# A change to a kernel

A Trainium2 kernel in Tile for eight cores. Each change is traced through the code before it is run; then its result is given, and at the end why.

## The reference

~~~python
import numpy as np
import jax
import jax.numpy as jnp
def _softmax(x, axis=-1):
    return jax.nn.softmax(x, axis=axis)
def _gelu(x):
    return jax.nn.gelu(x, approximate=True)
def _silu(x):
    return jax.nn.silu(x)
def _sigmoid(x):
    return jax.nn.sigmoid(x)
def _layernorm(x, axis=-1, eps=1e-05):
    m = jnp.mean(x, axis=axis, keepdims=True)
    v = jnp.var(x, axis=axis, keepdims=True)
    return (x - m) / jnp.sqrt(v + eps)
def _scatter_add(tgt, idx, src, axis=0):
    return tgt.at[idx].add(src)
def _segment_sum(src, seg, n):
    return jax.ops.segment_sum(src, seg, n)
kernel_name = 'mk_recurrent_d1_jaxref_r4_e8a0e9'
def setup_float32(seed: int=0):
    np.random.seed(seed)
    _w = jnp.asarray
    def _L0_attn_setup():
        import jax, jax.numpy as jnp
        import numpy as np
        N_HEAD = 16
        WINDOW = 128
        CAUSAL = False
        def _window_attention(x, w_in, b_in, w_out, b_out):
            B, T, D = x.shape
            H = N_HEAD
            hd = D // H
            scale = 1.0 / jnp.sqrt(jnp.float32(hd))
            qkv = jnp.einsum('btd,ed->bte', x, w_in) + b_in
            q, k, v = jnp.split(qkv, 3, axis=-1)
            q = q.reshape(B, T, H, hd).transpose(0, 2, 1, 3)
            k = k.reshape(B, T, H, hd).transpose(0, 2, 1, 3)
            v = v.reshape(B, T, H, hd).transpose(0, 2, 1, 3)
            scores = jnp.einsum('bhqd,bhkd->bhqk', q, k) * scale
            idx = jnp.arange(T)
            diff = idx[:, None] - idx[None, :]
            if CAUSAL:
                allowed = (diff >= 0) & (diff <= WINDOW)
            else:
                allowed = jnp.abs(diff) <= WINDOW
            NEG = jnp.float32(-1e+30)
            scores = jnp.where(allowed[None, None, :, :], scores, NEG)
            attn = jax.nn.softmax(scores, axis=-1)
            ctx = jnp.einsum('bhqk,bhkd->bhqd', attn, v)
            ctx = ctx.transpose(0, 2, 1, 3).reshape(B, T, D)
            out = jnp.einsum('btd,ed->bte', ctx, w_out) + b_out
            return x + out
        key = jax.random.key(0)
        ks = jax.random.split(key, 5)
        B, T, D = (1, 1024, 256)
        x = jax.random.normal(ks[0], (B, T, D), dtype=jnp.float32)
        w_in = jax.random.normal(ks[1], (3 * D, D), dtype=jnp.float32) * 0.02
        b_in = jax.random.normal(ks[2], (3 * D,), dtype=jnp.float32) * 0.02
        w_out = jax.random.normal(ks[3], (D, D), dtype=jnp.float32) * 0.02
        b_out = jax.random.normal(ks[4], (D,), dtype=jnp.float32) * 0.02
        return {'x': x, 'w_in': w_in, 'b_in': b_in, 'w_out': w_out, 'b_out': b_out}
    _L0_attn_in = _L0_attn_setup()
    def _L0_ffn_setup():
        import jax, jax.numpy as jnp
        import numpy as np
        B, S, H, I, E = (2, 1024, 256, 128, 8)
        key = jax.random.key(0)
        ks = jax.random.split(key, 5)
        scale_h = 1.0 / np.sqrt(H)
        scale_i = 1.0 / np.sqrt(I)
        return {'hidden_states': jax.random.normal(ks[0], (B, S, H), dtype=jnp.float32), 'gate_w': jax.random.normal(ks[1], (E, H), dtype=jnp.float32) * scale_h, 'w_gate': jax.random.normal(ks[2], (E, I, H), dtype=jnp.float32) * scale_h, 'w_up': jax.random.normal(ks[3], (E, I, H), dtype=jnp.float32) * scale_h, 'w_down': jax.random.normal(ks[4], (E, H, I), dtype=jnp.float32) * scale_i}
    _L0_ffn_in = _L0_ffn_setup()
    _d = {'L0_attn_x': _L0_attn_in['x'], 'L0_attn_w_in': _L0_attn_in['w_in'], 'L0_attn_b_in': _L0_attn_in['b_in'], 'L0_attn_w_out': _L0_attn_in['w_out'], 'L0_attn_b_out': _L0_attn_in['b_out'], 'L0_ffn_gate_w': _L0_ffn_in['gate_w'], 'L0_ffn_w_gate': _L0_ffn_in['w_gate'], 'L0_ffn_w_up': _L0_ffn_in['w_up'], 'L0_ffn_w_down': _L0_ffn_in['w_down']}
    _x0 = _d['L0_attn_x']
    _d['L0_attn_x'] = jax.random.normal(jax.random.fold_in(jax.random.key(0), 1), (16, 512, 256), dtype=_x0.dtype)
    del _x0
    return _d
def reference_float32(L0_attn_x, L0_attn_w_in, L0_attn_b_in, L0_attn_w_out, L0_attn_b_out, L0_ffn_gate_w, L0_ffn_w_gate, L0_ffn_w_up, L0_ffn_w_down):
    def _L0_attn_ref(x, w_in, b_in, w_out, b_out):
        import jax, jax.numpy as jnp
        import numpy as np
        N_HEAD = 16
        WINDOW = 128
        CAUSAL = False
        def _window_attention(x, w_in, b_in, w_out, b_out):
            B, T, D = x.shape
            H = N_HEAD
            hd = D // H
            scale = 1.0 / jnp.sqrt(jnp.float32(hd))
            qkv = jnp.einsum('btd,ed->bte', x, w_in) + b_in
            q, k, v = jnp.split(qkv, 3, axis=-1)
            q = q.reshape(B, T, H, hd).transpose(0, 2, 1, 3)
            k = k.reshape(B, T, H, hd).transpose(0, 2, 1, 3)
            v = v.reshape(B, T, H, hd).transpose(0, 2, 1, 3)
            scores = jnp.einsum('bhqd,bhkd->bhqk', q, k) * scale
            idx = jnp.arange(T)
            diff = idx[:, None] - idx[None, :]
            if CAUSAL:
                allowed = (diff >= 0) & (diff <= WINDOW)
            else:
                allowed = jnp.abs(diff) <= WINDOW
            NEG = jnp.float32(-1e+30)
            scores = jnp.where(allowed[None, None, :, :], scores, NEG)
            attn = jax.nn.softmax(scores, axis=-1)
            ctx = jnp.einsum('bhqk,bhkd->bhqd', attn, v)
            ctx = ctx.transpose(0, 2, 1, 3).reshape(B, T, D)
            out = jnp.einsum('btd,ed->bte', ctx, w_out) + b_out
            return x + out
        return _window_attention(x, w_in, b_in, w_out, b_out)
    def _L0_ffn_ref(hidden_states, gate_w, w_gate, w_up, w_down):
        import jax, jax.numpy as jnp
        import numpy as np
        B, S, H, I, E = (2, 1024, 256, 128, 8)
        b, s, h = hidden_states.shape
        x = hidden_states.reshape(-1, h)
        logits = x @ gate_w.T
        top_v = jnp.max(logits, axis=-1)
        sel = jnp.argmax(logits, axis=-1)
        rw = jax.nn.sigmoid(top_v)
        out = jnp.zeros_like(x)
        n_exp = gate_w.shape[0]
        for e in range(n_exp):
            mask = (sel == e).astype(x.dtype)
            xs = x * (rw * mask)[:, None]
            g = xs @ w_gate[e].T
            u = xs @ w_up[e].T
            out = out + u * jax.nn.silu(g) @ w_down[e].T
        return out.reshape(b, s, h)
    x = L0_attn_x
    xn = _layernorm(x, axis=-1)
    s = _L0_attn_ref(xn, L0_attn_w_in, L0_attn_b_in, L0_attn_w_out, L0_attn_b_out)
    g = _silu(_L0_ffn_ref(xn, L0_ffn_gate_w, L0_ffn_w_gate, L0_ffn_w_up, L0_ffn_w_down))
    x = x + s * g
    return x
_drawn_inputs = setup_float32
def setup_float32(seed=0):
    import zlib
    import numpy as np
    out = dict(_drawn_inputs(seed))
    spreads = {}
    factors = {'L0_attn_w_in': 8.0, 'L0_attn_b_in': 8.0, 'L0_attn_w_out': 8.0, 'L0_attn_b_out': 8.0}
    for name, (base, spread) in spreads.items():
        noise = np.random.default_rng([zlib.crc32(name.encode()), seed]).standard_normal(out[name].shape)
        drawn = base * np.exp(spread * noise) if base else spread * noise
        out[name] = jnp.asarray(drawn.astype(out[name].dtype))
    for name, factor in factors.items():
        out[name] = (out[name] * factor).astype(out[name].dtype)
    return out
def setup_inputs():
    return {k: jnp.asarray(v).astype(jnp.bfloat16) for k, v in setup_float32(0).items()}
def reference(**inputs):
    out = reference_float32(**{k: v.astype(jnp.float32) for k, v in inputs.items()})
    return jax.tree.map(lambda v: v.astype(jnp.bfloat16), out)
~~~

## The kernel

This version passes the check below.

~~~python
from concourse import mybir, masks, bass
from concourse.libnrt import get_dma_mask_from_physical, logical_to_physical_core_id, PhysicalAddress
CORE = ("core_a", "core_b", "hbm")
BF = mybir.dt.bfloat16
F32 = mybir.dt.float32
ALU = mybir.AluOpType
ACT = mybir.ActivationFunctionType
AX = mybir.AxisListType
SYNC = mybir.DependencyInfo(mybir.DependencyClass.Sync, mybir.DependencyReason.DATA)
NT = 15
def input_shard_spec():
    return {"L0_attn_x": (CORE, None, None), "L0_ffn_w_gate": (CORE, None, None),
            "L0_ffn_w_up": (CORE, None, None), "L0_ffn_w_down": (CORE, None, None)}
def kernel(tc, ins, outs):
    nc = tc.nc
    x, out = ins["L0_attn_x"], outs[0]
    xv = x.rearrange("b (t p) d -> p (b t) d", p=128)
    ov = out.rearrange("(r b) (t p) d -> p r (b t) d", p=128, b=2)
    from contextlib import ExitStack
    with ExitStack() as es:
        const = es.enter_context(tc.sbuf_pool(name="const", bufs=1))
        work = es.enter_context(tc.sbuf_pool(name="work", bufs=2))
        ppool = es.enter_context(tc.sbuf_pool(name="pp", bufs=4))
        psA = es.enter_context(tc.psum_pool(name="psA", bufs=2))
        psB = es.enter_context(tc.psum_pool(name="psB", bufs=2))
        psM = es.enter_context(tc.psum_pool(name="psM", bufs=2))
        xs = const.tile([128, 8, 256], BF, name="xs")
        win_n = const.tile([128, 6, 256], BF, name="win_n")
        wiv = ins["L0_attn_w_in"].rearrange("(e p) d -> p e d", p=128)
        gw_n = const.tile([8, 256], BF, name="gw_n")
        we_n = const.tile([128, 6, 128], BF, name="we_n")
        wout_n = const.tile([128, 2, 256], BF, name="wout_n")
        bq_n = const.tile([128, 2], BF, name="bq_n")
        bv_n = const.tile([128, 2], BF, name="bv_n")
        bo_n = const.tile([1, 256], BF, name="bo_n")
        nc.sync.dma_start(out=xs[:, 0:2, :], in_=xv[:, 0:2, :])
        nc.scalar.dma_start(out=win_n[:, 0:4, :], in_=wiv[:, 0:4, :])
        nc.sync.dma_start(out=xs[:, 2:4, :], in_=xv[:, 2:4, :])
        nc.scalar.dma_start(out=bq_n[:], in_=ins["L0_attn_b_in"][0:256].rearrange("(e p) -> p e", p=128))
        nc.sync.dma_start(out=xs[:, 4:8, :], in_=xv[:, 4:8, :])
        nc.scalar.dma_start(out=gw_n[:], in_=ins["L0_ffn_gate_w"][:, :])
        nc.sync.dma_start(out=we_n[:, 0:2, :], in_=ins["L0_ffn_w_gate"].rearrange("o i (k d) -> i (o k) d", k=2))
        nc.scalar.dma_start(out=we_n[:, 2:4, :], in_=ins["L0_ffn_w_up"].rearrange("o i (k d) -> i (o k) d", k=2))
        nc.sync.dma_start(out=we_n[:, 4:6, :], in_=ins["L0_ffn_w_down"].rearrange("o (k p) i -> p (o k) i", p=128))
        nc.sync.dma_start(out=win_n[:, 4:6, :], in_=wiv[:, 4:6, :])
        nc.sync.dma_start(out=wout_n[:], in_=ins["L0_attn_w_out"].rearrange("(e p) d -> p e d", p=128))
        nc.sync.dma_start(out=bv_n[:], in_=ins["L0_attn_b_in"][512:768].rearrange("(e p) -> p e", p=128))
        nc.sync.dma_start(out=bo_n[:], in_=ins["L0_attn_b_out"].rearrange("(o d) -> o d", o=1))
        ident = const.tile([128, 128], BF, name="ident")
        masks.make_identity(nc, ident[:])
        shift = const.tile([128, 1], F32, name="shift")
        nc.vector.memset(shift[:], -64.0)
        ones = const.tile([128, 128], BF, name="ones")
        nc.vector.memset(ones[:], 1.0)
        mE = const.tile([128, 2], F32, name="mE")
        it = const.tile([128, 8], F32, name="it")
        nc.gpsimd.iota(it[:], [[1, 8]], base=-8, channel_multiplier=0, allow_small_or_imprecise_dtypes=True)
        pidx = const.tile([128, 1], mybir.dt.int32, name="pidx")
        nc.gpsimd.iota(pidx[:], [[0, 1]], base=0, channel_multiplier=1)
        par = const.tile([128, 1], mybir.dt.int32, name="par")
        nc.vector.tensor_scalar(par[:], pidx[:], 4, 1, ALU.logical_shift_right, ALU.bitwise_and)
        nc.vector.tensor_copy(mE[:, 1:2], par[:])
        nc.vector.tensor_scalar(mE[:, 0:1], mE[:, 1:2], -1.0, 1.0, ALU.mult, ALU.add)
        keep = const.tile([128, 2, 128], BF, name="keep")
        nc.gpsimd.affine_select(keep[:, 0, :], ones[:], pattern=[[1, 128]], compare_op=ALU.is_ge, fill=0.0, base=0, channel_multiplier=-1)
        nc.gpsimd.affine_select(keep[:, 1, :], ones[:], pattern=[[-1, 128]], compare_op=ALU.is_ge, fill=0.0, base=0, channel_multiplier=1)
        utri = const.tile([128, 128], BF, name="utri")
        nc.gpsimd.affine_select(utri[:], ones[:], pattern=[[1, 128]], compare_op=ALU.is_gt, fill=0.0, base=0, channel_multiplier=-1)
        k128 = const.tile([128, 8], F32, name="k128")
        nc.gpsimd.iota(k128[:], [[128, 8]], base=0, channel_multiplier=0, allow_small_or_imprecise_dtypes=True)
        jidx = const.tile([128, NT], F32, name="jidx")
        nc.gpsimd.iota(jidx[:], [[1, NT]], base=0, channel_multiplier=0, allow_small_or_imprecise_dtypes=True)
        ltri = const.tile([128, 8, 8], F32, name="ltri")
        nc.gpsimd.memset(ltri[:], 1.0)
        nc.gpsimd.affine_select(ltri[:], ltri[:], pattern=[[1, 8], [-1, 8]], compare_op=ALU.is_gt, fill=0.0, base=0, channel_multiplier=0)
        xd = nc.dram_tensor("xd", [NT * 128, 256], BF)
        yd = nc.dram_tensor("yd", [NT * 128, 256], BF)
        zt = const.tile([128, 256], BF, name="zt")
        nc.gpsimd.memset(zt[:], 0.0)
        zero_xd = nc.gpsimd.dma_start(out=xd.rearrange("(j p) d -> p j d", p=128), in_=zt[:].unsqueeze(1).to_broadcast([128, NT, 256]))
        front = [0]
        def wtile(shape, dt):
            front[0] += 1
            if front[0] % 2 and "moe" not in stored:
                return psM.tile(shape, dt, tag="w", name="wm")
            return psB.tile(shape, dt, tag="w", name="wb")
        stored = {}
        def evac(dst, src):
            nc.vector.tensor_copy(dst, src)
        stats = const.tile([128, 8, 6], F32, name="stats")
        mv = const.tile([128, 8, 2], F32, name="mv")
        rstd = const.tile([128, 8], F32, name="rstd")
        ve = const.tile([128, 8], F32, name="ve")
        mh = const.tile([128, 8], F32, name="mh")
        nc.vector.memset(mh[:], -0.5)
        xn = const.tile([128, 8, 256], BF, name="xn")
        xT = const.tile([128, 2, 8, 128], BF, name="xT")
        xnT = const.tile([128, 2, 8, 128], BF, name="xnT")
        def tposes(dst, src, p, copy):
            ps = wtile([128, 2, 2, 128], BF)
            for j in range(2):
                for dk in range(2):
                    nc.tensor.transpose(ps[:, dk, j, :], src[:, 2 * p + j, dk * 128:(dk + 1) * 128], ident[:])
            copy(dst[:, :, 2 * p:2 * p + 2, :], ps[:])
        def stats_of(p):
            ts = slice(2 * p, 2 * p + 2)
            for t in range(2 * p, 2 * p + 2):
                nc.vector.bn_stats(stats[:, t, :], xs[:, t, :])
            for t in range(2 * p, 2 * p + 2):
                nc.vector.bn_aggr(mv[:, t, :], stats[:, t, :])
            nc.vector.tensor_scalar(ve[:, ts], mv[:, ts, 1], 1e-5, None, ALU.add)
            nc.gpsimd.tensor_tensor(rstd[:, ts], ve[:, ts], mh[:, ts], ALU.pow)
        def normalise(p):
            for t in range(2 * p, 2 * p + 2):
                nc.vector.tensor_scalar(xn[:, t, :], xs[:, t, :], mv[:, t, 0:1], rstd[:, t:t + 1], ALU.subtract, ALU.mult)
        def norm(p):
            if p < 2:
                normalise(p)
            tposes(xnT, xn, p, evac)
        def norm_w(t):
            if t in (4, 6):
                normalise(t // 2)
            xweight(t)
        winT = const.tile([128, 2, 6, 128], BF, name="winT")
        woT = const.tile([128, 2, 2, 128], BF, name="woT")
        bq = const.tile([128, 2], F32, name="bq")
        qT = const.tile([128, 2, 1024], BF, name="qT")
        kX = const.tile([128, 2, 2, 1024], BF, name="kX")
        v1 = const.tile([128, 8, 16, 17], BF, name="v1")
        nc.gpsimd.memset(v1[:, :, :, 16:17], 1.0)
        co = const.tile([1, 256], BF, name="co")
        def win_qk():
            ps = wtile([128, 2, 4, 128], BF)
            for e in (0, 2, 1, 3):
                for dk in range(2):
                    nc.tensor.transpose(ps[:, dk, e, :], win_n[:, e, dk * 128:(dk + 1) * 128], ident[:])
            nc.scalar.copy(winT[:, :, 0:4, :], ps[:])
        def win_vo():
            ps = wtile([128, 2, 4, 128], BF)
            for e in range(2):
                for dk in range(2):
                    nc.tensor.transpose(ps[:, dk, e, :], win_n[:, 4 + e, dk * 128:(dk + 1) * 128], ident[:])
                    nc.tensor.transpose(ps[:, dk, 2 + e, :], wout_n[:, e, dk * 128:(dk + 1) * 128], ident[:])
            evac(winT[:, :, 4:6, :], ps[:, :, 0:2, :])
            evac(woT[:], ps[:, :, 2:4, :])
        kfull = const.tile([128, 2, 1024], BF, name="kfull")
        def qk(p, et):
            sl = slice(256 * p, 256 * p + 256)
            xr = lambda dk: xnT[:, dk, 2 * p:2 * p + 2, :]
            ps = wtile([128, 256], F32)
            for dk in range(2):
                nc.tensor.matmul(ps[:], winT[:, dk, 2 + et, :], xr(dk), start=dk == 0, stop=dk == 1)
            pq = wtile([128, 256], F32)
            for dk in range(2):
                nc.tensor.matmul(pq[:], winT[:, dk, et, :], xr(dk), start=dk == 0, stop=dk == 1)
            if p < 2:
                nc.scalar.activation(qT[:, et, sl], pq[:], ACT.Identity, bias=bq[:, et:et + 1])
                nc.vector.tensor_scalar(kX[:, 0, et, sl], ps[:], mE[:, 0:1], None, ALU.mult)
                nc.vector.tensor_scalar(kX[:, 1, et, sl], ps[:], mE[:, 1:2], None, ALU.mult)
            else:
                nc.vector.tensor_copy(kfull[:, et, sl], ps[:])
                nc.gpsimd.tensor_scalar(kX[:, 0, et, sl], kfull[:, et, sl], mE[:, 0:1], None, ALU.mult)
                nc.gpsimd.tensor_scalar(kX[:, 1, et, sl], kfull[:, et, sl], mE[:, 1:2], None, ALU.mult)
                nc.vector.tensor_scalar(qT[:, et, sl], pq[:], bq[:, et:et + 1], None, ALU.add)
        def vproj(p):
            t = 2 * p
            ps = wtile([128, 2, 256], F32)
            for j in range(2):
                for dk in range(2):
                    nc.tensor.matmul(ps[:, j, :], xnT[:, dk, t + j, :], winT[:, dk, 4:6, :], start=dk == 0, stop=dk == 1)
            evac(v1[:, t:t + 2, :, 0:16], ps[:].rearrange("p j (h c) -> p j h c", c=16))
        def co_row():
            ps = wtile([1, 256], F32)
            for dk in range(2):
                nc.tensor.matmul(ps[:], bv_n[:, dk:dk + 1], woT[:, dk, :, :], start=dk == 0, stop=False)
            nc.tensor.matmul(ps[:], ones[0:1, 0:1], bo_n[:], start=False, stop=True)
            nc.vector.tensor_copy(co[:], ps[:])
        xw = const.tile([128, 8, 256], BF, name="xw")
        rw = const.tile([128, 8], F32, name="rw")
        slot = const.tile([128, 8], mybir.dt.uint32, name="slot")
        eid = const.tile([128, NT], mybir.dt.int32, name="eid")
        R8 = [128, 8, 8]
        gwT = const.tile([128, 2, 8], BF, name="gwT")
        def gw_t():
            psg = wtile([128, 2, 8], BF)
            for dk in range(2):
                nc.tensor.transpose(psg[:, dk, :], gw_n[:, dk * 128:(dk + 1) * 128], ident[0:8, 0:8])
            evac(gwT[:], psg[:])
        def routing():
            lg = wtile([128, 9, 8], F32)
            for t in range(8):
                for dk in range(2):
                    nc.tensor.matmul(lg[:, t, :], xT[:, dk, t, :], gwT[:, dk, :], start=dk == 0, stop=dk == 1)
            for dk in range(2):
                nc.tensor.matmul(lg[:, 8, :], ones[:], gwT[:, dk, :], start=dk == 0, stop=dk == 1)
            G = const.tile([128, 8], F32, name="G")
            nc.vector.tensor_copy(G[:], lg[:, 8, :])
            yield 500
            L = const.tile(R8, F32, name="L")
            nc.vector.tensor_tensor(L[:], G[:].unsqueeze(1).to_broadcast(R8), mv[:, :, 0:1].to_broadcast(R8), ALU.mult)
            nc.vector.tensor_tensor(L[:], lg[:, 0:8, :], L[:], ALU.subtract)
            top = const.tile([128, 8], F32, name="top")
            nc.vector.tensor_reduce(top[:], L[:], AX.X, ALU.max)
            eq = const.tile(R8, F32, name="eq")
            nc.vector.tensor_tensor(eq[:], L[:], top[:].unsqueeze(2).to_broadcast(R8), ALU.is_equal)
            nc.vector.tensor_tensor(eq[:], eq[:], it[:].unsqueeze(1).to_broadcast(R8), ALU.mult)
            first = const.tile([128, 8], F32, name="first")
            nc.vector.tensor_reduce(first[:], eq[:], AX.X, ALU.min)
            oh = const.tile(R8, BF, name="oh")
            nc.vector.tensor_tensor(oh[:], it[:].unsqueeze(1).to_broadcast(R8), first[:].unsqueeze(2).to_broadcast(R8), ALU.is_equal)
            yield 0
            rk = wtile([128, 9, 8], F32)
            nc.tensor.matmul(rk[:, 0:8, :], utri[:], oh[:], start=True, stop=False, skip_group_check=True)
            for t in range(8):
                if t == 0:
                    nc.tensor.matmul(rk[:, 8, :], ones[:], oh[:, 0, :], start=False, stop=False, skip_group_check=True)
                    nc.tensor.matmul(rk[:, 1:8, :], ones[:], oh[:, 0:1, :].to_broadcast([128, 7, 8]), start=False, stop=False, skip_group_check=True)
                else:
                    nc.tensor.matmul(rk[:, t + 1:9, :], ones[:], oh[:, t:t + 1, :].to_broadcast([128, 8 - t, 8]), start=False, stop=t == 7, skip_group_check=True)
            yield 400
            z = const.tile([128, 8], F32, name="z")
            nc.vector.tensor_tensor(z[:], top[:], rstd[:], ALU.mult)
            nc.scalar.activation(rw[:], z[:], ACT.Tanh, scale=0.5)
            nc.vector.tensor_scalar(rw[:], rw[:], 0.5, 0.5, ALU.mult, ALU.add)
            yield 0
            tot = const.tile([128, 8], F32, name="tot")
            nc.vector.tensor_copy(tot[:], rk[:, 8, :])
            tmp = const.tile(R8, F32, name="tmp")
            nc.vector.tensor_tensor(tmp[:], tot[:].unsqueeze(2).to_broadcast(R8), k128[:].unsqueeze(1).to_broadcast(R8), ALU.is_gt)
            ce = const.tile([128, 8], F32, name="ce")
            nc.vector.tensor_reduce(ce[:], tmp[:], AX.X, ALU.add)
            nc.vector.tensor_tensor(tmp[:], ltri[:], ce[:].unsqueeze(1).to_broadcast(R8), ALU.mult)
            be = const.tile([128, 8], F32, name="be")
            nc.vector.tensor_reduce(be[:], tmp[:], AX.X, ALU.add)
            b128 = const.tile([128, 8], F32, name="b128")
            nc.vector.tensor_scalar(b128[:], be[:], 128.0, None, ALU.mult)
            tmp2 = const.tile(R8, F32, name="tmp2")
            nc.vector.tensor_tensor(tmp2[:], rk[:, 0:8, :], b128[:].unsqueeze(1).to_broadcast(R8), ALU.add)
            nc.vector.tensor_tensor(tmp2[:], tmp2[:], oh[:], ALU.mult)
            sf = const.tile([128, 8], F32, name="sf")
            nc.vector.tensor_reduce(sf[:], tmp2[:], AX.X, ALU.add)
            nc.vector.tensor_copy(slot[:], sf[:])
            nc.vector.tensor_tensor(be[:], be[:], ce[:], ALU.add)
            R15 = [128, NT, 8]
            tmp3 = const.tile(R15, F32, name="tmp3")
            nc.vector.tensor_tensor(tmp3[:], jidx[:].unsqueeze(2).to_broadcast(R15), be[:].unsqueeze(1).to_broadcast(R15), ALU.is_ge)
            ef = const.tile([128, NT], F32, name="ef")
            nc.vector.tensor_reduce(ef[:], tmp3[:], AX.X, ALU.add)
            nc.vector.tensor_scalar(eid[:], ef[:], 7.0, None, ALU.min)
        scat = []
        def xweight(t):
            nc.vector.tensor_scalar(xw[:, t, :], xn[:, t, :], rw[:, t:t + 1], None, ALU.mult)
        def scatter(t):
            i = nc.gpsimd.indirect_dma_start(out=xd[:, :], out_offset=bass.IndirectOffsetOnAxis(ap=slot[:, t:t + 1], axis=0), in_=xw[:, t, :], in_offset=None)
            for p in scat:
                tc.declare_no_dep(i.ins, p.ins.name, reason="slots are unique")
            scat.append(i)
        wmine = const.tile([128, 768], BF, name="wmine")
        wall = const.tile([128, 8, 768], BF, name="wall")
        def wexp():
            ps = wtile([128, 6, 128], BF)
            for i in range(6):
                nc.tensor.transpose(ps[:, i, :], we_n[:, i, :], ident[:])
            evac(wmine[:].rearrange("p (i c) -> p i c", c=128), ps[:])
            with tc.collective(replica_groups=[list(range(8))], shared_outs=[wall[:]], sems=1) as cc:
                cc.remote_dma_broadcast_einops(wall[:], wmine[:], remote_sem=cc.sems[0], repeat="R p f -> S p R f")
                cc.wait_inc(cc.sems[0], 16, acquire=[wall[:]])
            stored['wexp'] = 1
        xsrt = const.tile([128, NT, 256], BF, name="xsrt")
        ysil = const.tile([128, NT, 256], BF, name="ysil")
        gt = const.tile([128, 8, 256], BF, name="gt")
        groups = [(0, 4), (4, 8), (8, 12), (12, 15)]
        regs = {}
        def moe_load():
            for g0, g1 in groups:
                ld = nc.sync.dma_start(out=xsrt[:, g0:g1, :], in_=xd[g0 * 128:g1 * 128, :].rearrange("(j p) d -> p j d", p=128))
                for p in scat:
                    tc.add_manual_dep(ld.ins, p.ins.name, SYNC, reason="sorted rows")
            _, vals = nc.values_load_multi_w_load_instructions(eid[0:1, 0:NT], engines=[mybir.EngineType.PE], min_val=0, max_val=7,
                                                               skip_runtime_bounds_check_because="clamped to 0..7 above")
            for j in range(NT):
                regs[j] = vals[j]
        def moe(gi):
            g0, g1 = groups[gi]
            n = g1 - g0
            ps = psM.tile([128, 2, 4, 128], BF, tag="w")
            for j in range(n):
                for dk in range(2):
                    nc.tensor.transpose(ps[:, dk, j, :], xsrt[:, g0 + j, dk * 128:(dk + 1) * 128], ident[:])
            xsT = work.tile([128, 2, 4, 128], BF, tag="xsT")
            evac(xsT[:, :, 0:n, :], ps[:, :, 0:n, :])
            yield 900
            gp = psM.tile([128, 4, 128], F32, tag="w")
            up = psM.tile([128, 4, 128], F32, tag="w")
            for j in range(n):
                yield 450
                for i, dst in enumerate((gp, up)):
                    for dk in range(2):
                        o = 256 * i + 128 * dk
                        nc.tensor.matmul(dst[:, j, :], wall[:, bass.ds(regs[g0 + j], 1), o:o + 128], xsT[:, dk, j, :], start=dk == 0, stop=dk == 1)
            yield 450
            th = work.tile([128, 4, 128], F32, tag="th")
            nc.scalar.activation(th[:, 0:n, :], gp[:, 0:n, :], ACT.Tanh, scale=0.5)
            hh = work.tile([128, 4, 128], BF, tag="hh")
            nc.vector.scalar_tensor_tensor(th[:, 0:n, :], th[:, 0:n, :], 1.0, gp[:, 0:n, :], ALU.add, ALU.mult)
            nc.vector.tensor_tensor(hh[:, 0:n, :], th[:, 0:n, :], up[:, 0:n, :], ALU.mult)
            yield 600
            yield 500
            for j0 in range(0, n, 2):
                m = min(2, n - j0)
                yp = psM.tile([128, 2, 256], F32, tag="w")
                for j in range(m):
                    nc.tensor.matmul(yp[:, j, :], hh[:, j0 + j, :], wall[:, bass.ds(regs[g0 + j0 + j], 1), 512:768], start=True, stop=True)
                yield 500
                ty = work.tile([128, 2, 256], F32, tag="ty")
                nc.scalar.activation(ty[:, 0:m, :], yp[:, 0:m, :], ACT.Tanh, scale=0.25)
                nc.vector.scalar_tensor_tensor(ysil[:, g0 + j0:g0 + j0 + m, :], ty[:, 0:m, :], 1.0, yp[:, 0:m, :], ALU.add, ALU.mult)
            nc.sync.dma_start(out=yd[g0 * 128:g1 * 128, :].rearrange("(j p) d -> p j d", p=128), in_=ysil[:, g0:g1, :])
        def gather(t):
            nc.gpsimd.indirect_dma_start(out=gt[:, t, :], out_offset=None, in_=yd[:, :], in_offset=bass.IndirectOffsetOnAxis(ap=slot[:, t:t + 1], axis=0))
        NCH = 8
        mine = [const.tile([128, 1, 256], BF, name=f"mine{i}") for i in range(NCH)]
        recv = [const.tile([128, 8, 1, 256], BF, name=f"recv{i}") for i in range(NCH)]
        P = {}
        ops = [(b, kt, et, gp, par) for b in range(2) for kt in range(4) for et in range(2) for gp in range(2) for par in range(2)]
        PS = {}
        def span(kt):
            return max(kt - 1, 0), min(kt + 2, 4)
        def score(i):
            b, kt, et, gp, par = ops[i]
            g0, g1 = span(kt)
            n = (g1 - g0) * 128
            ps = PS[i] = psA.tile([128, 2, 512], F32, tag="s", name="s")
            for j in range(2):
                r = 32 * (2 * gp + j)
                nc.tensor.matmul(ps[:, j, 0:n], kX[r:r + 32, par, et, b * 512 + kt * 128:b * 512 + kt * 128 + 128],
                                 qT[r:r + 32, et, b * 512 + g0 * 128:b * 512 + g1 * 128], start=True, stop=True)
        def expo(i, on_dve):
            b, kt, et, gp, par = ops[i]
            g0, g1 = span(kt)
            n = (g1 - g0) * 128
            if (b, kt) not in P:
                P[(b, kt)] = ppool.tile([128, 16, 384], BF, tag="P", name="P")
            Pt = P[(b, kt)]
            h0 = et * 8 + 4 * gp + par
            off = (g0 - (kt - 1)) * 128
            nc.scalar.activation(Pt[:, h0:h0 + 3:2, off:off + n], PS.pop(i)[:, :, 0:n], ACT.Exp, bias=shift[:, 0:1], scale=0.25)
            if gp == 1 and par == 1:
                hs = slice(et * 8, et * 8 + 8)
                for side in range(2):
                    if kt == 3 * side:
                        continue
                    blk = Pt[:, hs, 256 * side:256 * side + 128]
                    if on_dve and side == 1:
                        nc.vector.tensor_tensor(blk, blk, keep[:, side:side + 1, :].to_broadcast([128, 8, 128]), ALU.mult)
                    else:
                        sg = 2 * side - 1
                        nc.gpsimd.affine_select(blk, blk, pattern=[[0, 8], [-sg, 128]], compare_op=ALU.is_ge, fill=0.0, base=0, channel_multiplier=sg)
        sbuf_s = const.tile([128, 8, 256], F32, name="sbuf_s")
        ctxs = {}
        def finish_a(t):
            b, qt = t // 4, t % 4
            cp = wtile([128, 16, 17], F32)
            kts = [k for k in (qt - 1, qt, qt + 1) if 0 <= k < 4]
            for h in range(16):
                for k in kts:
                    o = (qt - (k - 1)) * 128
                    nc.tensor.matmul(cp[:, h, :], P[(b, k)][:, h, o:o + 128], v1[:, b * 4 + k, h, :], start=k == kts[0], stop=k == kts[-1])
                if h % 4 == 3:
                    yield 4 * 30 * len(kts)
            rd = work.tile([128, 16], F32, tag="rd")
            nc.vector.reciprocal(rd[:], cp[:, :, 16])
            ctx = ctxs[t] = work.tile([128, 16, 16], BF, tag="ctx", name="ctx")
            nc.vector.tensor_tensor(ctx[:], cp[:, :, 0:16], rd[:].unsqueeze(2).to_broadcast([128, 16, 16]), ALU.mult)
            yield 500
        def finish_b(t):
            cf = ctxs[t][:].rearrange("p a b -> p (a b)")
            ps = wtile([128, 2, 128], BF)
            for dk in range(2):
                nc.tensor.transpose(ps[:, dk, :], cf[:, dk * 128:(dk + 1) * 128], ident[:])
            cT = work.tile([128, 2, 128], BF, tag="cT")
            nc.vector.tensor_copy(cT[:], ps[:])
            po = wtile([128, 256], F32)
            nc.tensor.matmul(po[:], ident[:], xn[:, t, :], start=True, stop=False)
            nc.tensor.matmul(po[:], ones[0:1, :], co[:], start=False, stop=False)
            yield 500
            for dk in range(2):
                nc.tensor.matmul(po[:], cT[:, dk, :], woT[:, dk, :, :], start=False, stop=dk == 1)
            if t < SPLIT:
                nc.vector.tensor_copy(sbuf_s[:, t, :], po[:])
                stored[t] = 1
            else:
                combine(t, po[:])
            yield 500
        done = {}
        def send(cc, i):
            for arm in tc.SwitchCoreId([mybir.EngineType.Pool, mybir.EngineType.SP]):
                rank = arm.logical % 8
                base = arm.logical - rank
                phys = [logical_to_physical_core_id(base + r, arm.node_id_4, trn_type="TRN2") for r in range(8)]
                if rank == 0:
                    cc.wait_entry_barrier(synchronizes=[recv[i][:]])
                    inc = sum(bin(get_dma_mask_from_physical(phys[r], phys[0])).count("1") for r in range(1, 8))
                    cc.wait_inc(cc.sems[i], inc, acquire=[recv[i][:]])
                    nc.sync.dma_start(out=ov[:, 0, i, :], in_=mine[i][:, 0, :])
                    nc.sync.dma_start(out=ov[:, 1:8, i, :], in_=recv[i][:, 1:8, 0, :])
                else:
                    pa = PhysicalAddress.from_phys(phys[0], node_id=arm.node_id_4)
                    cc.remote_dma(recv[i][:, rank, :, :], mine[i][:], remote_sem=cc.sems[i], pid=pa.pnc,
                                  routing_id=pa.rid, dma_engine_mask=get_dma_mask_from_physical(phys[rank], phys[0]))
        def combine(t, src):
            sg = work.tile([128, 256], F32, tag="sg")
            nc.vector.scalar_tensor_tensor(sg[:], src, 0.25, gt[:, t, :], ALU.mult, ALU.mult)
            nc.vector.tensor_tensor(mine[t][:, 0, :], sg[:], xs[:, t, :], ALU.add)
            done[t] = now[0]
        SPLIT = 6
        now = [0]
        def one(cost, f, *a):
            f(*a)
            yield cost
        def both(t):
            yield from finish_a(t)
            yield 0
            yield from finish_b(t)
        E = mybir.EngineType
        with ExitStack() as ms:
            ms.enter_context(tc.manual_schedule(engines={E.PE, E.Activation}))
            r = routing()
            stats_of(0)
            nc.gpsimd.tensor_copy(bq[:], bq_n[:])
            win_qk()
            stats_of(1)
            gw_t()
            for p in range(3):
                tposes(xT, xs, p, nc.scalar.copy)
            norm(0)
            stats_of(2)
            stats_of(3)
            tposes(xT, xs, 3, nc.scalar.copy)
            qk(0, 0)
            next(r)
            score(0)
            score(1)
            qk(0, 1)
            norm(1)
            wexp()
            def route():
                yield from one(700, qk, 1, 0)
                yield from r
                yield from one(700, qk, 1, 1)
            state = dict(routed=None, loaded=None, moe=None)
            gathered, sent = {}, []
            def route_then_note():
                yield from route()
                state["routed"] = now[0]
            def moe_all():
                stored["moe"] = 1
                for g in range(4):
                    yield from moe(g)
                state["moe"] = now[0]
            bg = [(0, route_then_note()), (8, one(0, int)), (0, one(800, win_vo)), (0, one(600, vproj, 0)), (0, one(600, vproj, 1)), (0, one(300, co_row)), (0, one(1000, norm, 2)), (0, one(1000, norm, 3))]
            bg += [(0, one(700, qk, p, et)) for p in (2, 3) for et in range(2)]
            bg += [(18, both(0)), (0, one(600, vproj, 2)), (0, one(600, vproj, 3)), (26, both(1)), (34, both(2)), (35, both(3)),
                   (50, both(4)), (58, both(5))]
            cur = dict(bg=None, moe=None)
            queue = dict(bg=bg, moe=[(0, moe_all())])
            def step(name, i):
                while True:
                    if cur[name] is None:
                        if not queue[name] or queue[name][0][0] > i:
                            return None
                        cur[name] = queue[name].pop(0)[1]
                    try:
                        return next(cur[name])
                    except StopIteration:
                        cur[name] = None
            cc = None
            for i in range(64):
                now[0] = i
                expo(i, state["moe"] is not None and i < state["moe"] + 14)
                if i + 2 < 64:
                    score(i + 2)
                if state["routed"] is not None and i > state["routed"] and len(scat) < 8:
                    norm_w(len(scat))
                    scatter(len(scat))
                    if len(scat) == 8:
                        moe_load()
                        state["loaded"] = i
                elif state["moe"] is not None and i > state["moe"] and len(gathered) < 8:
                    t = len(gathered)
                    gather(t)
                    gathered[t] = i
                budget = 600
                while budget > 0:
                    used = None
                    if state["loaded"] is not None and i >= state["loaded"] + 7:
                        used = step("moe", i)
                    c = step("bg", i)
                    if c is None and used is None:
                        break
                    budget -= (c or 0) + (used or 0) + 50
                for t in range(SPLIT):
                    if t in stored and t not in done and t in gathered and i >= gathered[t] + 5:
                        combine(t, sbuf_s[:, t, :])
                        break
                if cc is None and state["loaded"] is not None:
                    cc = ms.enter_context(tc.collective(replica_groups=[list(range(8))], shared_outs=[r[:] for r in recv], sems=NCH))
                for t in range(8):
                    if t in done and t not in sent and i >= done[t] + 4:
                        send(cc, t)
                        sent.append(t)
                        break
            for name in ("moe", "bg"):
                while step(name, 99) is not None:
                    pass
            for t in range(len(gathered), 8):
                gather(t)
            for t in range(SPLIT):
                if t not in done:
                    combine(t, sbuf_s[:, t, :])
            for t in (6, 7):
                for _ in both(t):
                    pass
            for t in range(8):
                if t not in sent:
                    send(cc, t)
~~~

## The check

Each version is built for the chip and then run in the instruction-level simulator with its race detector on. The run must end, and the outputs must be finite and agree with the reference within bounds. A version can fail by a data race, a semaphore race, a deadlock, NaN or inf, wrong values, a read of memory that it has not written, or a refusal by the build. The simulator fills memory that was never written with NaN and refuses most reads of bytes that still belong to an earlier tile. Tile gives a tile its slot at its first write; tiles of one tag take their slots in the order in which the code first writes them, while other ready work may be reordered; a deadlock over slots is found when the kernel is built.

## Change 1, to the kernel above

~~~diff
--- before.py
+++ after.py
@@ -128,7 +128,7 @@
         kX = const.tile([128, 2, 2, 1024], BF, name="kX")
         v1 = const.tile([128, 8, 16, 17], BF, name="v1")
         nc.gpsimd.memset(v1[:, :, :, 16:17], 1.0)
-        co = const.tile([1, 256], BF, name="co")
+        co = const.tile([128, 256], BF, name="co")
         def win_qk():
             ps = wtile([128, 2, 4, 128], BF)
             for e in (0, 2, 1, 3):
@@ -144,24 +144,26 @@
             evac(winT[:, :, 4:6, :], ps[:, :, 0:2, :])
             evac(woT[:], ps[:, :, 2:4, :])
         kfull = const.tile([128, 2, 1024], BF, name="kfull")
-        def qk(p, et):
+        def kproj(p, et):
             sl = slice(256 * p, 256 * p + 256)
-            xr = lambda dk: xnT[:, dk, 2 * p:2 * p + 2, :]
             ps = wtile([128, 256], F32)
             for dk in range(2):
-                nc.tensor.matmul(ps[:], winT[:, dk, 2 + et, :], xr(dk), start=dk == 0, stop=dk == 1)
+                nc.tensor.matmul(ps[:], winT[:, dk, 2 + et, :], xnT[:, dk, 2 * p:2 * p + 2, :], start=dk == 0, stop=dk == 1)
+            nc.vector.tensor_copy(kfull[:, et, sl], ps[:])
+            nc.vector.tensor_scalar(kX[:, 0, et, sl], kfull[:, et, sl], mE[:, 0:1], None, ALU.mult)
+            nc.vector.tensor_scalar(kX[:, 1, et, sl], kfull[:, et, sl], mE[:, 1:2], None, ALU.mult)
+        def qproj(p, et):
+            sl = slice(256 * p, 256 * p + 256)
             pq = wtile([128, 256], F32)
             for dk in range(2):
-                nc.tensor.matmul(pq[:], winT[:, dk, et, :], xr(dk), start=dk == 0, stop=dk == 1)
+                nc.tensor.matmul(pq[:], winT[:, dk, et, :], xnT[:, dk, 2 * p:2 * p + 2, :], start=dk == 0, stop=dk == 1)
             if p < 2:
                 nc.scalar.activation(qT[:, et, sl], pq[:], ACT.Identity, bias=bq[:, et:et + 1])
-                nc.vector.tensor_scalar(kX[:, 0, et, sl], ps[:], mE[:, 0:1], None, ALU.mult)
-                nc.vector.tensor_scalar(kX[:, 1, et, sl], ps[:], mE[:, 1:2], None, ALU.mult)
             else:
-                nc.vector.tensor_copy(kfull[:, et, sl], ps[:])
-                nc.gpsimd.tensor_scalar(kX[:, 0, et, sl], kfull[:, et, sl], mE[:, 0:1], None, ALU.mult)
-                nc.gpsimd.tensor_scalar(kX[:, 1, et, sl], kfull[:, et, sl], mE[:, 1:2], None, ALU.mult)
                 nc.vector.tensor_scalar(qT[:, et, sl], pq[:], bq[:, et:et + 1], None, ALU.add)
+        def qk(p, et):
+            kproj(p, et)
+            qproj(p, et)
         def vproj(p):
             t = 2 * p
             ps = wtile([128, 2, 256], F32)
@@ -169,12 +171,13 @@
                 for dk in range(2):
                     nc.tensor.matmul(ps[:, j, :], xnT[:, dk, t + j, :], winT[:, dk, 4:6, :], start=dk == 0, stop=dk == 1)
             evac(v1[:, t:t + 2, :, 0:16], ps[:].rearrange("p j (h c) -> p j h c", c=16))
+        nc.gpsimd.memset(co[:], 0.0)
         def co_row():
             ps = wtile([1, 256], F32)
             for dk in range(2):
                 nc.tensor.matmul(ps[:], bv_n[:, dk:dk + 1], woT[:, dk, :, :], start=dk == 0, stop=False)
             nc.tensor.matmul(ps[:], ones[0:1, 0:1], bo_n[:], start=False, stop=True)
-            nc.vector.tensor_copy(co[:], ps[:])
+            nc.vector.tensor_copy(co[0:1, :], ps[:])
         xw = const.tile([128, 8, 256], BF, name="xw")
         rw = const.tile([128, 8], F32, name="rw")
         slot = const.tile([128, 8], mybir.dt.uint32, name="slot")
@@ -289,29 +292,30 @@
                     nc.tensor.transpose(ps[:, dk, j, :], xsrt[:, g0 + j, dk * 128:(dk + 1) * 128], ident[:])
             xsT = work.tile([128, 2, 4, 128], BF, tag="xsT")
             evac(xsT[:, :, 0:n, :], ps[:, :, 0:n, :])
-            yield 900
+            yield
             gp = psM.tile([128, 4, 128], F32, tag="w")
             up = psM.tile([128, 4, 128], F32, tag="w")
             for j in range(n):
-                yield 450
+                if j == 2:
+                    yield
                 for i, dst in enumerate((gp, up)):
                     for dk in range(2):
                         o = 256 * i + 128 * dk
                         nc.tensor.matmul(dst[:, j, :], wall[:, bass.ds(regs[g0 + j], 1), o:o + 128], xsT[:, dk, j, :], start=dk == 0, stop=dk == 1)
-            yield 450
+            yield
             th = work.tile([128, 4, 128], F32, tag="th")
             nc.scalar.activation(th[:, 0:n, :], gp[:, 0:n, :], ACT.Tanh, scale=0.5)
             hh = work.tile([128, 4, 128], BF, tag="hh")
             nc.vector.scalar_tensor_tensor(th[:, 0:n, :], th[:, 0:n, :], 1.0, gp[:, 0:n, :], ALU.add, ALU.mult)
             nc.vector.tensor_tensor(hh[:, 0:n, :], th[:, 0:n, :], up[:, 0:n, :], ALU.mult)
-            yield 600
-            yield 500
+            yield
+            yield
             for j0 in range(0, n, 2):
                 m = min(2, n - j0)
                 yp = psM.tile([128, 2, 256], F32, tag="w")
                 for j in range(m):
                     nc.tensor.matmul(yp[:, j, :], hh[:, j0 + j, :], wall[:, bass.ds(regs[g0 + j0 + j], 1), 512:768], start=True, stop=True)
-                yield 500
+                yield
                 ty = work.tile([128, 2, 256], F32, tag="ty")
                 nc.scalar.activation(ty[:, 0:m, :], yp[:, 0:m, :], ACT.Tanh, scale=0.25)
                 nc.vector.scalar_tensor_tensor(ysil[:, g0 + j0:g0 + j0 + m, :], ty[:, 0:m, :], 1.0, yp[:, 0:m, :], ALU.add, ALU.mult)
@@ -366,13 +370,13 @@
                 for k in kts:
                     o = (qt - (k - 1)) * 128
                     nc.tensor.matmul(cp[:, h, :], P[(b, k)][:, h, o:o + 128], v1[:, b * 4 + k, h, :], start=k == kts[0], stop=k == kts[-1])
-                if h % 4 == 3:
-                    yield 4 * 30 * len(kts)
+                if h == 7:
+                    yield
             rd = work.tile([128, 16], F32, tag="rd")
             nc.vector.reciprocal(rd[:], cp[:, :, 16])
             ctx = ctxs[t] = work.tile([128, 16, 16], BF, tag="ctx", name="ctx")
             nc.vector.tensor_tensor(ctx[:], cp[:, :, 0:16], rd[:].unsqueeze(2).to_broadcast([128, 16, 16]), ALU.mult)
-            yield 500
+            yield
         def finish_b(t):
             cf = ctxs[t][:].rearrange("p a b -> p (a b)")
             ps = wtile([128, 2, 128], BF)
@@ -380,10 +384,10 @@
                 nc.tensor.transpose(ps[:, dk, :], cf[:, dk * 128:(dk + 1) * 128], ident[:])
             cT = work.tile([128, 2, 128], BF, tag="cT")
             nc.vector.tensor_copy(cT[:], ps[:])
+            yield
             po = wtile([128, 256], F32)
             nc.tensor.matmul(po[:], ident[:], xn[:, t, :], start=True, stop=False)
-            nc.tensor.matmul(po[:], ones[0:1, :], co[:], start=False, stop=False)
-            yield 500
+            nc.tensor.matmul(po[:], ones[:], co[:], start=False, stop=False)
             for dk in range(2):
                 nc.tensor.matmul(po[:], cT[:, dk, :], woT[:, dk, :, :], start=False, stop=dk == 1)
             if t < SPLIT:
@@ -391,7 +395,7 @@
                 stored[t] = 1
             else:
                 combine(t, po[:])
-            yield 500
+            yield
         done = {}
         def send(cc, i):
             for arm in tc.SwitchCoreId([mybir.EngineType.Pool, mybir.EngineType.SP]):
@@ -420,7 +424,6 @@
             yield cost
         def both(t):
             yield from finish_a(t)
-            yield 0
             yield from finish_b(t)
         E = mybir.EngineType
         with ExitStack() as ms:
@@ -445,9 +448,9 @@
             norm(1)
             wexp()
             def route():
-                yield from one(700, qk, 1, 0)
+                yield from one(0, qk, 1, 0)
                 yield from r
-                yield from one(700, qk, 1, 1)
+                yield from one(0, qk, 1, 1)
             state = dict(routed=None, loaded=None, moe=None)
             gathered, sent = {}, []
             def route_then_note():
@@ -458,10 +461,10 @@
                 for g in range(4):
                     yield from moe(g)
                 state["moe"] = now[0]
-            bg = [(0, route_then_note()), (8, one(0, int)), (0, one(800, win_vo)), (0, one(600, vproj, 0)), (0, one(600, vproj, 1)), (0, one(300, co_row)), (0, one(1000, norm, 2)), (0, one(1000, norm, 3))]
-            bg += [(0, one(700, qk, p, et)) for p in (2, 3) for et in range(2)]
-            bg += [(18, both(0)), (0, one(600, vproj, 2)), (0, one(600, vproj, 3)), (26, both(1)), (34, both(2)), (35, both(3)),
-                   (50, both(4)), (58, both(5))]
+            bg = [(0, route_then_note())] + [(0, one(0, *f)) for f in (
+                (win_vo,), (vproj, 0), (vproj, 1), (co_row,), (norm, 2), (norm, 3), (kproj, 2, 0), (qproj, 2, 0), (qproj, 3, 0))]
+            bg += [(18, both(0))] + [(0, one(0, *f)) for f in ((kproj, 2, 1), (qproj, 2, 1), (qproj, 3, 1), (kproj, 3, 0), (kproj, 3, 1))]
+            bg += [(26, both(1)), (0, one(0, vproj, 2)), (34, both(2)), (0, one(0, vproj, 3)), (35, both(3)), (50, both(4)), (58, both(5))]
             cur = dict(bg=None, moe=None)
             queue = dict(bg=bg, moe=[(0, moe_all())])
             def step(name, i):
@@ -471,7 +474,8 @@
                             return None
                         cur[name] = queue[name].pop(0)[1]
                     try:
-                        return next(cur[name])
+                        next(cur[name])
+                        return True
                     except StopIteration:
                         cur[name] = None
             cc = None
@@ -490,15 +494,11 @@
                     t = len(gathered)
                     gather(t)
                     gathered[t] = i
-                budget = 600
-                while budget > 0:
-                    used = None
-                    if state["loaded"] is not None and i >= state["loaded"] + 7:
-                        used = step("moe", i)
-                    c = step("bg", i)
-                    if c is None and used is None:
-                        break
-                    budget -= (c or 0) + (used or 0) + 50
+                if state["loaded"] is not None and i >= state["loaded"] + 7:
+                    step("moe", i)
+                step("bg", i)
+                if i < 8:
+                    step("bg", i)
                 for t in range(SPLIT):
                     if t in stored and t not in done and t in gathered and i >= gathered[t] + 5:
                         combine(t, sbuf_s[:, t, :])
~~~

### Trace

1. Hunks in order.
   - `co` grows from [1,256] to [128,256]. It costs 512 bytes per partition, as before, since a small tile is reserved on all partitions.
   - `qk` splits into `kproj` and `qproj`. Both touch `kfull`, `kX`, `qT`, `xnT` and one `wtile` each. The `kX` masks for all p now run on VectorE from `kfull`.
   - `nc.gpsimd.memset(co[:], 0.0)` is added, and the row copy becomes `co[0:1, :]`.
   - `moe`: yields lose their values; the per-j yield becomes one at `j == 2`.
   - `finish_a` yields at `h == 7`. `finish_b` yields after the `cT` copy, and `ones[:]` replaces `ones[0:1, :]`.
   - `both` loses a yield, and the `one` costs in `route` become 0.
   - `bg` is rewritten: the entry `(8, one(0, int))` is gone, and the projections are reordered.
   - `step` returns True. The budget loop becomes one moe step and one bg step per i, with a second bg step while `i < 8`.

2. `co`. Does `ones[:]` (K=128) against `co[:]` read unwritten rows? The memset over all 128 rows is written in the code before `co_row` is called, and the copy then overwrites row 0. Rows 1 to 127 add zero, so the product equals co row 0 broadcast. This is legal: bf16 in SBUF on both sides, fp32 in PSUM, one group `start` to `stop`. It closes on the memset.

3. `kproj`. `kfull[:, et, sl]` is written by `tensor_copy` from PSUM and then read twice on VectorE. Tile supplies the semaphores for these same-engine dependencies on VectorE. `mE` is written in the prologue. The rounding of k to bf16 before masking changes nothing, since the mask is 0 or 1 and `kX` is bf16. It closes.

4. Step count of bg, by hand. `next(r)` in the prologue stops at `yield 500`. Then:
   - i=0, first step: `qk(1,0)`, stops at the yield of `one`.
   - i=0, second step: routing through `oh`, `yield 0`.
   - i=1: the `rk` matmuls (`yield 400`), then `rw` (`yield 0`).
   - i=2, first step: slots and `eid`, routing ends, `qk(1,1)` runs, yield.
   - i=2, second step: `state["routed"] = now[0]` gives 2. The generator ends, the `while True` pops the next entry, and `win_vo` runs.
   - i=3: `vproj(0)`, `vproj(1)`.
   - i=4: `co_row`, then `norm(2)`.
   - i=5: `norm(3)`, then `kproj(2,0)`.
   - i=6: `qproj(2,0)`, `qproj(3,0)`.
   - i=7 to 17: the head `(18, both(0))` blocks.

5. Early scores. `score(8)`, emitted at i=6, needs `qT[:, 0, 0:384]` and `kX` of et 0; `qk(1,0)` ran at i=0. `score(12)`, emitted at i=10, needs et 1; `qk(1,1)` ran at i=2. `vproj` at i=3 reads `winT[:, dk, 4:6, :]`, written by `win_vo` at i=2. These orders hold.

6. `norm(2)` at i=4. Who writes `xn[:, 4, :]` and `xn[:, 5, :]` first? `norm` has `if p < 2: normalise(p)`, so for p=2 it goes straight to `tposes(xnT, xn, p, evac)`. The only other call of `normalise` is in `norm_w`: `if t in (4, 6): normalise(t // 2)`.
   `norm_w(len(scat))` runs under `state["routed"] is not None and i > state["routed"]`, once per i. With routed = 2 the calls are t=0 at i=3, t=1 at i=4, t=2 at i=5, t=3 at i=6, t=4 at i=7, t=5 at i=8, t=6 at i=9, t=7 at i=10. Hence `normalise(2)` is written in the code at i=7 and `normalise(3)` at i=9.

7. The four transposes of `norm(2)` are written at i=4, three trips before the first write of `xn[:, 4:6, :]`; those of `norm(3)` at i=5, four trips before `xn[:, 6:8, :]` is written. Can Tile move the write ahead? Its dependencies follow the traced accesses: the later VectorE write is a write after read against the transpose, so it is held behind it. PE is also under `manual_schedule`, so its order stays the code's.
   Did anything else fill those bytes? `xn` is a `const` tile with its own slot, and only `normalise(0)` and `normalise(1)` wrote blocks 0 to 3. The transposes therefore read never-written SBUF. The removed `(8, one(0, int))` was what held the bg entries after `route_then_note` back to i=8 or later.

8. Where it goes. Those bytes feed, through `tposes`, `xnT` blocks 4 to 7, then `kproj(2,0)`, `qT`, `kX` and `v1` for the second batch, and `score(32)`. The fault does not depend on timing: every schedule that keeps the traced dependencies has the read first. There is no race, because the later write waits for the read.

9. Remaining bg trips. `both(0)` takes i=18 to 21; `kproj(2,1)` i=22; `qproj(2,1)` 23; `qproj(3,1)` 24; `kproj(3,0)` 25; `kproj(3,1)` 26. `score(36)` is emitted at i=34 and `score(48)` at i=46, so all are in time. `both(1)` takes 27 to 30, `vproj(2)` 31, `both(2)` 34 to 37, `vproj(3)` 38, `both(3)` 39 to 42.

10. Does slot reuse in `ppool` (4 bufs) form a cycle? `P[(1,0)]` is first written at i=32, after `both(1)` ended its reads of `P[(0,0)]`. `P[(1,1)]` at i=40 follows `both(2)`, and `P[(1,2)]` at i=48 follows `both(3)`. No cycle appears.

11. PSUM tags. `loaded` = 10, so moe starts at i=17 and sets `stored["moe"]`. From then on `wtile` uses only psB, and `cp` held over one yield from i=18 shares psB with nothing but its own chain. Each moe group has 7 yields, so 28 steps end near i=45; gathers follow at about 46 to 53. The banks come to 4 + 2 + 2 = 8. No deadlock shows.

12. Weighing. One fault is certain: the PE transposes of `xn[:, 4:8, :]` come before any write of those bytes. NaN is its consequence, since the simulator fills such memory with NaN, so a report as NaN is the near alternative. The forecast is a read of memory that was never written, met at `norm(2)`.

Verdict before the run: it reads memory that it has not written, or goes out of bounds (chance of passing: 3 in 100).

### Result

The version produced NaN or inf.

~~~text
concourse.bass_interp.WorkerFailure: Worker process crashed during simulation: 1 (exit code 1), 2 (exit code 1), 3 (exit code 1), 4 (exit code 1), 5 (exit code 1), 6 (exit code 1), 7 (exit code 1), 8 (exit code 1)
Worker 1 raised bass_rust.NonfiniteError: wb_481 has 65536 nan elements, 100%
(The other workers' errors are in this exception's `raised`, and on stderr.)
~~~

## Trying a fix

Steps 6 and 7 found this fault. The 65536 NaN elements of `wb_481`, 100%, match one `[128, 2, 2, 128]` tile of `tposes`, likely in `norm(2)` or `norm(3)`. Normalising inside `norm` for every p supplies the missing write and keeps the early projections.

~~~diff
--- before.py
+++ after.py
@@ -115,10 +115,7 @@
                 nc.vector.tensor_scalar(xn[:, t, :], xs[:, t, :], mv[:, t, 0:1], rstd[:, t:t + 1], ALU.subtract, ALU.mult)
         def norm(p):
-            if p < 2:
-                normalise(p)
+            normalise(p)
             tposes(xnT, xn, p, evac)
         def norm_w(t):
-            if t in (4, 6):
-                normalise(t // 2)
             xweight(t)
         winT = const.tile([128, 2, 6, 128], BF, name="winT")
~~~

`normalise(2)` and `normalise(3)` now come at i=4 and i=5, just before their transposes; `stats_of` for both pairs is in the prologue. `xweight(4)` at i=7 and `xweight(6)` at i=9 still follow them. No tile or PSUM slot is added. The remaining risk is a second fault that the NaN hid, in the new interleaving of moe and attention; the traced counts for scores, `P` slots and PSUM show none. Chance of passing: 89 in 100.

The patched version passed the check.

The pass confirms that the fault is gone; the patched version was not run on a chip. It cures the fault: the write now precedes the read. Blocks 4 to 7 give up their place in the scatter branch. A guard of 8 on `norm(2)` would also serve, at the cost of the early projections. The name `wb_481` narrows the tile to that of `norm(2)`, which makes the 24th `wtile` call, an even one and so "wb"; `norm(3)` makes the 25th, "wm".

## Why change 1 failed

Tile orders dependent accesses as traced, so a write written later in the code cannot supply an earlier read. The same `if p < 2` stood in the passing kernel. There `(8, one(0, int))` and the step costs put `norm(2)` at i=11 and `norm(3)` at i=12, after both writes.

On a chip the harm would be real (not run): `xnT` blocks 4 to 7 would hold leftover bytes, spoiling q, k and v of the second batch.

The trace in hindsight. The cause was right; the reported kind was not quite: the verdict forecast "it reads memory that it has not written", while the run reported NaN, which step 12 had named as the near alternative. Steps 6 and 7 decided it, and they hold. Recounting confirms step 4's trips, the i=7 and i=9 writes, and step 11's 28 yields ending moe at i=45. Step 1 is wrong on one point: it says that `kproj` and `qproj` both touch `kfull`, `kX` and `qT`, but only `kproj` touches `kfull` and `kX`, and only `qproj` touches `qT`. The failing version was built, which shows that no deadlock over slots arises in steps 10 and 11; its run stopped at the NaN, so it settles nothing in step 9; the patched version, with the same schedule of steps, passes.

To carry over. When work is moved earlier in a hand-written schedule, list for each moved read which call writes its bytes and at which trip. Look especially at producers guarded by a condition such as `if p < 2`, whose other cases are written from another place in the loop, here the scatter branch.
